# A change to a kernel

A Trainium2 kernel in Tile for eight cores. Each change is traced through the code before it is run; then its result is given, and at the end why.

## The inputs

From the reference program:

~~~python
kernel_name = 'mk_prb_d1_jaxref_r8_33c943'
~~~

The reference program's inputs, by name, type and shape, before any split over the cores:

~~~text
L0_attn_hidden_states: bfloat16 [16, 512, 128]
L0_attn_Wq: bfloat16 [128, 128]
L0_attn_bq: bfloat16 [128]
L0_attn_Wk: bfloat16 [32, 128]
L0_attn_bk: bfloat16 [32]
L0_attn_Wv: bfloat16 [32, 128]
L0_attn_bv: bfloat16 [32]
L0_attn_Wo: bfloat16 [128, 128]
L0_attn_bo: bfloat16 [128]
L0_ffn_w_gate: bfloat16 [352, 128]
L0_ffn_w_up: bfloat16 [352, 128]
L0_ffn_w_down: bfloat16 [128, 352]
~~~

## The kernel

This version passes the check below.

~~~python
import numpy as np
import ml_dtypes
import concourse.bass as bass
from concourse.libnrt import PhysicalAddress, get_dma_mask_from_physical, logical_to_physical_core_id
from concourse import mybir
DT = mybir.dt
F32, BF16, F16, U16, U32 = DT.float32, DT.bfloat16, DT.float16, DT.uint16, DT.uint32
A = mybir.AluOpType
AF = mybir.ActivationFunctionType
AX = mybir.AxisListType.X
SEQ, D, NB = 512, 128, 2
I, IB = 352, 22
EPS = 1e-5
SC = 1.0 / float(np.sqrt(8.0))
BETA = 2.0
DEN_LO = 1e-30
RAW_HI = 75.0 * float(np.sqrt(8.0))
ET = mybir.EngineType
def input_shard_spec():
    return {"L0_attn_hidden_states": (("core_a", "core_b", "hbm"), None, None)}
def _rope_table():
    inv = 1.0 / 10000.0 ** (np.arange(0, 8, 2, dtype=np.float32) / 8)
    pos = np.arange(SEQ, dtype=np.float32)
    ang = pos[:, None] * inv[None, :].astype(np.float32)
    s, c = np.sin(ang), np.cos(ang)
    t = np.concatenate([c, c, -s, s], -1).astype(np.float32)
    return np.ascontiguousarray(t.reshape(128, 4 * 16))
def kernel(tc, ins, outs):
    nc = tc.nc
    dve, act, pool, pe, sync = nc.vector, nc.scalar, nc.gpsimd, nc.tensor, nc.sync
    x_d = ins["L0_attn_hidden_states"]
    W = {k: ins["L0_attn_" + k] for k in ("Wq", "bq", "Wk", "bk", "Wv", "bv", "Wo", "bo")}
    wg_d, wu_d, wd_d = (ins["L0_ffn_w_" + k] for k in ("gate", "up", "down"))
    out_d = outs[0]
    ident_d = nc.inline_tensor(np.eye(128).astype(ml_dtypes.bfloat16), name="c_ident")
    rope_d = nc.inline_tensor(_rope_table(), name="c_rope")
    with (
        tc.tile_pool(name="const", bufs=1) as cp,
        tc.tile_pool(name="work", bufs=2) as wp,
        tc.tile_pool(name="psum", bufs=1, space=bass.MemoryType.PSUM) as pp,
    ):
        recv = cp.tile([128, 8, NB, 4, 128], BF16, name="recv")
        with tc.collective(replica_groups=[list(range(8))], shared_outs=[recv[:]], sems=3) as cc:
            if True:
                emit(tc, cc, cp, wp, pp, recv, nc, dve, act, pool, pe, sync, x_d, W, wg_d, wu_d, wd_d, out_d, ident_d, rope_d)
def emit(tc, cc, cp, wp, pp, recv, nc, dve, act, pool, pe, sync, x_d, W, wg_d, wu_d, wd_d, out_d, ident_d, rope_d):
    def side(shape, dt, name):
        return pp.tile(shape, dt, name=name, tag="side", bufs=2)
    def sring(name, shape=(128, 1024), dt=F32):
        return pp.tile(list(shape), dt, name=name, tag="S", bufs=2)
    ident = cp.tile([128, 128], BF16, name="ident")
    rope = cp.tile([128, 4, 16], F32, name="rope")
    xb = [cp.tile([128, 4, 128], BF16, name=f"xb{b}") for b in range(NB)]
    wq_sb = cp.tile([128, 128], BF16, name="wq_sb")
    wkv_sb = cp.tile([64, 128], BF16, name="wkv_sb")
    wo_sb = cp.tile([128, 128], BF16, name="wo_sb")
    b4 = cp.tile([4, 192], BF16, name="b4")
    bq4 = cp.tile([4, 128], BF16, name="bq4")
    bo1 = cp.tile([1, 128], BF16, name="bo1")
    wgu_sb = cp.tile([88, 8, 128], BF16, name="wgu_sb")
    wd_sb = cp.tile([128, I], BF16, name="wd_sb")
    def ld_x(b):
        sync.dma_start(out=xb[b][:], in_=x_d[b, :, :].rearrange("(p j) d -> p j d", j=4))
    def row4(v):
        return v[:].rearrange("(p n) -> p n", p=1).to_broadcast([4, v.shape[0]])
    warm = cp.tile([128, 1], F32, name="warm")
    dve.memset(warm[:], 0.0)
    act.activation(warm[:], warm[:], AF.Exp)
    ld_x(0)
    sync.dma_start(out=ident[:], in_=ident_d[:, :])
    sync.dma_start(out=wq_sb[:], in_=W["Wq"][:, :])
    sync.dma_start(out=wkv_sb[0:32, :], in_=W["Wk"][:, :])
    sync.dma_start(out=wkv_sb[32:64, :], in_=W["Wv"][:, :])
    sync.dma_start(out=rope[:], in_=rope_d[:, :].rearrange("p (j c) -> p j c", j=4))
    sync.dma_start(out=bq4[:], in_=row4(W["bq"]))
    sync.dma_start(out=b4[:, 128:160], in_=row4(W["bk"]))
    sync.dma_start(out=b4[:, 160:192], in_=row4(W["bv"]))
    sync.dma_start(out=wgu_sb[:, 0:4, :], in_=wg_d[:, :].rearrange("(c p) k -> p c k", p=88))
    sync.dma_start(out=wgu_sb[:, 4:8, :], in_=wu_d[:, :].rearrange("(c p) k -> p c k", p=88))
    ld_x(1)
    sync.dma_start(out=wd_sb[:], in_=wd_d[:, :])
    sync.dma_start(out=wo_sb[:], in_=W["Wo"][:, :])
    sync.dma_start(out=bo1[:], in_=W["bo"][:].rearrange("(p n) -> p n", p=1))
    mhalf = cp.tile([128, 4], F32, name="mhalf")
    cmat = cp.tile([128, 128], F32, name="cmat")
    ones = cp.tile([128, 128], BF16, name="ones")
    ones_f = cp.tile([128, 128], F32, name="ones_f")
    ident16 = cp.tile([128, 128], F16, name="ident16")
    ident4 = cp.tile([128, 128], F32, name="ident4")
    ones_pad = cp.tile([128, 56], BF16, name="ones_pad")
    q_pad = [cp.tile([128, 4, 16, 32], BF16, name=f"q_pad{b}") for b in range(NB)]
    k_pad = [cp.tile([128, 4, 2, 4, 32], BF16, name=f"k_pad{b}") for b in range(NB)]
    vpad = [cp.tile([128, 4, 4, 56], BF16, name=f"vpad{b}") for b in range(NB)]
    def zero(eng, t, pat):
        eng.memset(t.rearrange(pat).bitcast(F32), 0.0)
    pool.memset(mhalf[:], -0.5)
    zero(dve, q_pad[0][:], "p j h d -> p (j h d)")
    dve.memset(cmat[:], BETA / (8.0 * SEQ))
    zero(pool, k_pad[0][:], "p j r g d -> p (j r g d)")
    zero(pool, vpad[0][:], "p j g d -> p (j g d)")
    for r in range(2):
        pool.memset(k_pad[0][:, :, r, r::2, 8:9], 1.0)
    def late_consts():
        zero(pool, q_pad[1][:], "p j h d -> p (j h d)")
        zero(pool, k_pad[1][:], "p j r g d -> p (j r g d)")
        zero(pool, vpad[1][:], "p j g d -> p (j g d)")
        for r in range(2):
            pool.memset(k_pad[1][:, :, r, r::2, 8:9], 1.0)
    wqkvT = cp.tile([128, 192], BF16, name="wqkvT")
    def centre(w, n, nm):
        acc = cp.tile([128, 1], F32, name=f"cacc_{nm}")
        junk = wp.tile([128, 128], BF16, name="cjunk")
        act.activation(junk[0:n, :], w[:], AF.Copy, scale=-1.0 / D, accum_out=acc[0:n, :])
        act.activation(w[:], w[:], AF.Identity, bias=acc[0:n, :])
    woT = cp.tile([128, 128], BF16, name="woT")
    def prep_wo():
        ps = side([128, 128], BF16, "wops")
        wop = wp.tile([128, 128], BF16, name="wop")
        dve.tensor_copy(
            wop[:].rearrange("p (r a c) -> p a r c", r=2, a=2), wo_sb[:].rearrange("p (a r c) -> p a r c", r=2, a=2)
        )
        pe.transpose(ps[:], wop[:], ident[:])
        dve.tensor_copy(woT[:], ps[:])
    brow4 = cp.tile([4, 4, 192], BF16, name="brow4")
    def prep_bias():
        act.copy(
            b4[:, 0:128].rearrange("p (h g d) -> p g h d", g=4, h=4), bq4[:].rearrange("p (g h d) -> p g h d", g=4, h=4)
        )
        for j in range(4):
            act.activation(brow4[:, j, :], b4[:], AF.Copy, scale=ident4[0:4, j : j + 1])
    wguT = cp.tile([128, 2, 352], F16, name="wguT")
    wdT = cp.tile([128, 3, 128], BF16, name="wdT")
    def grid_v(a, shape, nm):
        v = wp.tile(shape, F32, name=f"v_{nm}", tag="wv", bufs=3)
        dve.tensor_scalar(v[:].bitcast(U32), a.bitcast(U32), 0x7F800000, 0x00400000, A.bitwise_and, A.bitwise_or)
        dve.tensor_scalar(v[:], v[:], 1.5, float(2**22), A.max, A.mult)
        return v
    def grid_q(a, v):
        pool.tensor_tensor(a, a, v[:], A.add)
        pool.tensor_tensor(a, a, v[:], A.subtract)
    def wscale(src, shape_b, nm, mulfin):
        bm = wp.tile(shape_b, F32, name=f"bm_{nm}", tag="wbm")
        dve.tensor_reduce(bm[:], src, AX, A.max, apply_absolute_value=True)
        s = wp.tile(shape_b, F32, name=f"s_{nm}", tag="wsc")
        dve.tensor_scalar(s[:], bm[:], 1.0 / 6.0, 1e-12, A.mult, A.max)
        r = wp.tile(shape_b, F32, name=f"r_{nm}", tag="wr")
        dve.reciprocal(r[:], s[:])
        dve.tensor_scalar(r[:], r[:], 1.0 - 2.0**-21, None, A.mult)
        if mulfin != 1.0:
            dve.tensor_scalar(s[:], s[:], mulfin, None, A.mult)
        return s, r
    wq16, wst = {}, {}
    def w_scale(w):
        if w == "d":
            src, n, nb = wd_sb[:].rearrange("p (b i) -> p b i", i=16), 128, IB
        else:
            src, n, nb = wgu_sb[:, 4 * w : 4 * w + 4, :].rearrange("p c (b i) -> p (c b) i", i=16), 88, 32
        s, r = wscale(src, [n, nb], f"w{w}", 0.5 if w == "d" else 1.0)
        a = wp.tile([n, nb, 16], F32, name="wa", tag="wa", bufs=3)
        pool.tensor_tensor(a[:], src, r[:].unsqueeze(2).to_broadcast([n, nb, 16]), A.mult)
        wst[w] = (a, s, n, nb)
    def w_v(w):
        a, s, n, nb = wst[w]
        v = grid_v(a[:], [n, nb, 16], f"w{w}")
        grid_q(a[:], v)
        if w == "d":
            wq = wp.tile([128, 352], BF16, name="wdq", tag="wdq")
            o = wq[:].rearrange("p (i b) -> p b i", b=IB)
        else:
            wq = wp.tile([88, 4, 128], F16, name="wq16", tag="wq16")
            o = wq[:].rearrange("p c (b i) -> p (c b) i", i=16)
        pool.tensor_tensor(o, a[:], s[:].unsqueeze(2).to_broadcast([n, nb, 16]), A.mult)
        wq16[w] = wq
    def w_tr(w):
        ps = side([128, 352], F16, "wgps")
        for c in range(4):
            pe.transpose(ps[:, 88 * c : 88 * c + 88], wq16[w][:, c, :], ident16[0:88, 0:88])
        dve.tensor_copy(wguT[:, w, :].rearrange("p (i b) -> p i b", b=IB), ps[:].rearrange("p (b i) -> p i b", i=16))
    def wd_tr():
        ps = side([128, 3, 128], BF16, "wdps")
        for c, n in enumerate((128, 128, 96)):
            pe.transpose(ps[0:n, c, :], wq16["d"][:, 128 * c : 128 * c + n], ident[:])
        dve.tensor_copy(wdT[:, 0:2, :], ps[:, 0:2, :])
        dve.tensor_copy(wdT[0:96, 2, :], ps[0:96, 2, :])
    st = [dict() for _ in range(NB)]
    now = [0]
    def front(b, fast):
        S = st[b]
        xps = side([128, 512], BF16, "xps")
        for j in range(4):
            pe.transpose(xps[:, 128 * j : 128 * j + 128], xb[b][:, j, :], ident[:])
        stats = wp.tile([128, 4, 6], F32, name="stats")
        mv = cp.tile([128, 4, 2], F32, name=f"mv{b}")
        for j in range(4):
            dve.bn_stats(stats[:, j, :], xb[b][:, j, :])
        for j in range(4):
            dve.bn_aggr(mv[:, j, :], stats[:, j, :])
        ve = wp.tile([128, 4], F32, name="ve")
        dve.tensor_scalar(ve[:], mv[:, :, 1], EPS, None, A.add)
        rstd = cp.tile([128, 4], F32, name=f"rstd{b}")
        pool.tensor_tensor(rstd[:], ve[:], mhalf[:], A.pow)
        sd = wp.tile([128, 4], BF16, name="sd")
        pool.tensor_tensor(sd[:], ve[:], rstd[:], A.mult)
        rp = wp.tile([128, 4, 16], F32, name="rp")
        pool.tensor_tensor(rp[:], rope[:], rstd[:].unsqueeze(2).to_broadcast([128, 4, 16]), A.mult)
        S.update(mv=mv, rstd=rstd)
        if fast:
            dve.tensor_copy(ident4[:], ident[:])
            centre(wq_sb, 128, "q")
        xT = wp.tile([128, 512], BF16, name="xT")
        (act.copy if fast else dve.tensor_copy)(xT[:], xps[:])
        if fast:
            centre(wkv_sb, 64, "kv")
            ps = side([128, 192], BF16, "wps")
            pe.transpose(ps[:, 0:128], wq_sb[:], ident[:])
            pe.transpose(ps[:, 128:192], wkv_sb[:], ident[0:64, 0:64])
            act.copy(
                wqkvT[:, 0:128].rearrange("p (h g d) -> p g h d", g=4, h=4),
                ps[:, 0:128].rearrange("p (g h d) -> p g h d", g=4, h=4),
            )
            act.copy(wqkvT[:, 128:192], ps[:, 128:192])
            prep_bias()
            xcentre(b)
            xq_a(b)
            pool.tensor_copy(ident16[:], ident[:])
            late_consts()
        yield
        yield
        yield
        yield
        sps = side([4, 128], BF16, "sps4")
        pe.transpose(sps[:], sd[:], ident[:])
        sdT = wp.tile([4, 128], BF16, name="sdT")
        (act.copy if fast else dve.tensor_copy)(sdT[:], sps[:])
        yield
        yield
        if fast:
            t = sring("qkvps", (128, 4, 256))
            parts = [(t, 0, 4)]
        else:
            parts = [(None, 0, 2), (None, 2, 2)]
        t1 = wp.tile([128, 4, 20, 8], BF16, name="t1")
        t2 = wp.tile([128, 4, 20, 8], BF16, name="t2")
        for t, j0, nj in parts:
            if t is None:
                t = side([128, 2, 256], F32, "qkvps1")
            for j in range(nj):
                pe.matmul(
                    t[:, j, 0:192], xT[:, 128 * (j0 + j) : 128 * (j0 + j) + 128], wqkvT[:], start=(j % 2 == 0),
                    stop=False, skip_group_check=True,
                )
            for j in range(nj):
                pe.matmul(
                    t[:, j, 0:192], sdT[:], brow4[:, j0 + j, :], start=False, stop=(j % 2 == 1), skip_group_check=True
                )
            js = slice(j0, j0 + nj)
            qk = t[:, :, 0:160].rearrange("p j (h d) -> p j h d", d=8)
            for lo, hi in ((16, 20), (0, 16)) if fast else ((0, 20),):
                n = hi - lo
                dve.tensor_tensor(
                    t1[:, js, lo:hi, :], qk[:, :, lo:hi, :], rp[:, js, 0:8].unsqueeze(2).to_broadcast([128, nj, n, 8]),
                    A.mult,
                )
                for o in range(2):
                    dve.tensor_tensor(
                        t2[:, js, lo:hi, 4 * o : 4 * o + 4], qk[:, :, lo:hi, 1 - o :: 2],
                        rp[:, js, 8 + 4 * o : 12 + 4 * o].unsqueeze(2).to_broadcast([128, nj, n, 4]), A.mult,
                    )
                if fast and lo:
                    k_add(b, t1, t2, dve)
            if fast:
                for j in range(4):
                    act.activation(
                        vpad[b][:, j, :, 24:32], t[:, j, 160:192].rearrange("p (g d) -> p g d", d=8), AF.Copy,
                        scale=rstd[:, j : j + 1],
                    )
            else:
                dve.tensor_tensor(
                    vpad[b][:, js, :, 24:32], t[:, :, 160:192].rearrange("p j (g d) -> p j g d", d=8),
                    rstd[:, js].unsqueeze(2).unsqueeze(2).to_broadcast([128, nj, 4, 8]), A.mult,
                )
            yield
            yield
            yield
        if not fast:
            k_add(b, t1, t2, dve)
        dve.tensor_tensor(q_pad[b][:, :, :, 0:8], t1[:, :, 0:16, :], t2[:, :, 0:16, :], A.add)
        yield
        yield
        yield
        ss = wp.tile([128, 4, 20], F32, name="ss")
        kps = side([128, 4], F32, "kps")
        kr = wp.tile([128, 4], F32, name="kr")
        for r in range(2):
            dve.tensor_reduce(
                ss[:, :, 16 + r : 20 : 2], k_pad[b][:, :, r, r::2, 0:8], AX, A.add, apply_absolute_value=True
            )
        for j in range(4):
            pe.matmul(kps[:], cmat[:], ss[:, j, 16:20], start=(j == 0), stop=(j == 3))
        kT = cp.tile([128, 2, 512], BF16, name=f"kT{b}")
        qT = cp.tile([128, 4, 512], BF16, name=f"qT{b}")
        for r in range(2):
            kq = side([128, 512], BF16, "kTps")
            for j in range(4):
                pe.transpose(kq[:, 128 * j : 128 * j + 128], k_pad[b][:, j, r, :, :], ident[:])
            (act.copy if fast else dve.tensor_copy)(kT[:, r, :], kq[:])
            yield
        dve.tensor_reduce(ss[:, :, 0:16], q_pad[b][:, :, :, 0:8], AX, A.add, apply_absolute_value=True)
        dve.tensor_scalar(kr[:], kps[:], -1.0, None, A.mult)
        dve.tensor_tensor(
            q_pad[b][:, :, :, 8].rearrange("p j (h g) -> p j h g", g=4),
            ss[:, :, 0:16].rearrange("p j (h g) -> p j h g", g=4),
            kr[:].unsqueeze(1).unsqueeze(1).to_broadcast([128, 4, 4, 4]),
            A.mult,
        )
        S.update(kT=kT, qT=qT)
        yield
        yield
        yield
        for h in range(4):
            q_tr(b, h, act.copy if fast and h % 2 else dve.tensor_copy)
            yield
            yield
    def k_add(b, t1, t2, eng):
        for r in range(2):
            eng.tensor_tensor(
                k_pad[b][:, :, r, r::2, 0:8], t1[:, :, 16 + r : 20 : 2, :], t2[:, :, 16 + r : 20 : 2, :], A.add
            )
    def q_tr(b, h, cpy):
        qT = st[b]["qT"]
        ps = side([128, 512], BF16, "qTps")
        for j in range(4):
            pe.transpose(
                ps[:, 128 * j : 128 * j + 128], q_pad[b][:, j, 4 * h : 4 * h + 4, :], ident[:]
            )
        cpy(qT[:, h, :], ps[:])
    def mk_units(b):
        u = [(0, (h,), 0, 512) for h in range(4)]
        if b == 0:
            return u + [(j, (h,), 0, 512) for j in range(1, 4) for h in range(4)]
        for lo in (0, 256):
            u += [(j, (2 * hp, 2 * hp + 1), lo, 256) for j in range(1, 4) for hp in range(2)]
        return u
    units = [mk_units(b) for b in range(NB)]
    NSPEC = 7
    def s_mm(b, n, g, o):
        S = st[b]
        j, hs, lo, w = units[b][n]
        p0 = 64 * (g // 2)
        r = S["qT"][p0 : p0 + 64, hs[0] : hs[0] + len(hs), lo : lo + w]
        pe.matmul(
            o, S["kT"][p0 : p0 + 64, g % 2, 128 * j : 128 * j + 128], r, start=True, stop=True, tile_position=(p0, 0)
        )
    def pv(b, n, g, P):
        j, hs, lo, w = units[b][n]
        half, gg = g % 2, g // 2
        bank = st[b]["XY"][half]
        nq, dq = (gg, 2 + gg) if half == 0 else (2 + gg, gg)
        last = n == len(units[b]) - 1
        for i, h in enumerate(hs):
            o = 24 - 8 * h
            for pos, wgt in ((nq, vpad[b][:, j, g, o : o + 32]), (dq, ones_pad[:, o : o + 32])):
                pe.matmul(
                    bank[32 * pos : 32 * pos + 32, lo : lo + w], wgt, P[:, i * w : i * w + w], start=(n == 0), stop=last,
                    skip_group_check=True, tile_position=(0, 32 * pos),
                )
    halves = [(b, n, half) for b in range(NB) for n in range(len(units[b])) for half in range(2)]
    def attention():
        pend = []
        def flush(k):
            for _ in range(min(k, len(pend))):
                b, n, half, P = pend.pop(0)
                if n == 0 and half == 0:
                    st[b]["XY"] = [pp.tile([128, 512], F32, name=f"{nm}{b}", tag=nm) for nm in "XY"]
                for gg in range(2):
                    pv(b, n, 2 * gg + half, P[:, 512 * gg : 512 * gg + 512])
        def s_half(k):
            b, n, half = halves[k]
            t = sring("sps")
            for gg in range(2):
                s_mm(b, n, 2 * gg + half, t[:, 512 * gg : 512 * gg + 512])
            return t
        cur = s_half(0)
        for k, (b, n, half) in enumerate(halves):
            P = wp.tile([128, 1024], BF16, name="P", tag="P", bufs=10)
            act.activation(P[:], cur[:], AF.Exp, scale=SC)
            pend.append((b, n, half, P))
            nxt = s_half(k + 1) if k + 1 < len(halves) else None
            while pend[0][0] != b:
                flush(1)
            late = b == 1 and n < 3
            if late:
                if len(pend) > 6:
                    flush(1)
            else:
                flush(max(0, min(2, len(pend) - 1)))
            cur = nxt
            if n == NSPEC - 1 and half == 1:
                flush(len(pend))
                repair(b, k + 1, cur)
            yield k
        flush(len(pend))
        yield len(halves)
    def check_high(b):
        S = st[b]
        sq = wp.tile([128, 4, 20, 8], BF16, name="sq")
        for r in range(2):
            kk = k_pad[b][:, :, r, r::2, 0:8]
            pool.tensor_tensor(sq[:, :, 16 + r : 20 : 2, :], kk, kk, A.mult)
        pool.tensor_tensor(sq[:, :, 0:16, :], q_pad[b][:, :, :, 0:8], q_pad[b][:, :, :, 0:8], A.mult)
        yield
        s2 = wp.tile([128, 4, 20], F32, name="s2")
        dve.tensor_reduce(s2[:], sq[:], AX, A.add)
        km = wp.tile([128, 4], F32, name="km")
        dve.tensor_reduce(km[:], s2[:, :, 16:20].rearrange("p j g -> p g j"), AX, A.max)
        yield
        ps = side([128, 128], F32, "kmps")
        pe.transpose(ps[0:4, :], km[:], ident4[:])
        kx = wp.tile([4, 4], F32, name="kx")
        dve.tensor_reduce(kx[:, 0:1], ps[0:4, :], AX, A.max)
        dve.tensor_scalar(kx[:], ident4[0:4, 0:4], kx[:, 0:1], None, A.mult)
        yield
        ps2 = side([128, 4], F32, "kmps2")
        pe.matmul(ps2[:], ones_f[0:4, :], kx[:], start=True, stop=True)
        k2 = wp.tile([128, 4], F32, name="k2")
        dve.tensor_scalar(k2[:], ps2[:], 1.02, None, A.mult)
        u2 = wp.tile([128, 4, 16], F32, name="u2")
        dve.tensor_tensor(
            u2[:].rearrange("p j (h g) -> p j h g", g=4),
            s2[:, :, 0:16].rearrange("p j (h g) -> p j h g", g=4),
            k2[:].unsqueeze(1).unsqueeze(1).to_broadcast([128, 4, 4, 4]),
            A.mult,
        )
        c2 = wp.tile([128, 4, 16], F32, name="c2")
        dve.tensor_scalar(c2[:], q_pad[b][:, :, :, 8], -1.0, RAW_HI, A.mult, A.add)
        dve.tensor_tensor(c2[:], c2[:], c2[:], A.mult)
        dve.tensor_tensor(u2[:], u2[:], c2[:], A.is_gt)
        fl = cp.tile([128, 2], F32, name=f"fl{b}")
        dve.tensor_reduce(fl[:, 0:1], u2[:].rearrange("p j h -> p (j h)"), AX, A.max)
        S["fl"] = fl
        yield
    def check_low(b):
        S = st[b]
        mn = wp.tile([128, 1], F32, name="mn")
        dve.tensor_reduce(mn[64:128, :], S["XY"][0][64:128, :], AX, A.min)
        dve.tensor_reduce(mn[0:64, :], S["XY"][1][0:64, :], AX, A.min)
        dve.tensor_scalar(S["fl"][:, 1:2], mn[:], DEN_LO, None, A.is_lt)
    def check_flag(b):
        S = st[b]
        ps = side([1, 2], F32, "flps")
        pe.matmul(ps[:], ones_f[:, 0:1], S["fl"][:], start=True, stop=True)
        m = wp.tile([1, 1], F32, name="flm")
        dve.tensor_reduce(m[:], ps[:], AX, A.max)
        fi = cp.tile([1, 1], DT.int32, name=f"fi{b}")
        dve.tensor_scalar(fi[:], m[:], 1.0, None, A.min)
        S["fi"] = fi
    def repair(b, k, cur):
        S = st[b]
        r = nc.values_load(S["fi"][0:1, 0:1], engines=(ET.PE, ET.Activation, ET.DVE), min_val=0, max_val=1)
        with tc.If(r != 0):
            mx = wp.tile([128, 4, 16], F32, name="mx", bufs=1)
            for j in range(4):
                for h in range(4):
                    for g in range(4):
                        ps = side([128, 512], F32, "mxps")
                        pe.matmul(
                            ps[:], S["qT"][32 * g : 32 * g + 8, h, 128 * j : 128 * j + 128],
                            S["kT"][32 * g : 32 * g + 8, g % 2, :], start=True, stop=True, tile_position=(32 * g, 0),
                        )
                        dve.tensor_reduce(mx[:, j, 4 * h + g : 4 * h + g + 1], ps[:], AX, A.max)
            dve.tensor_scalar(q_pad[b][:, :, :, 8], mx[:], -1.0, None, A.mult)
            for h in range(4):
                q_tr(b, h, dve.tensor_copy)
            for n in range(NSPEC):
                for g in range(4):
                    ps = side([128, 512], F32, "redo")
                    s_mm(b, n, g, ps[:])
                    P = wp.tile([128, 512], BF16, name="Pr")
                    act.activation(P[:], ps[:], AF.Exp, scale=SC)
                    pv(b, n, g, P[:])
            bb, n, half = halves[k]
            for gg in range(2):
                s_mm(bb, n, 2 * gg + half, cur[:, 512 * gg : 512 * gg + 512])
    def evacuate(b, lo, w):
        S = st[b]
        X, Y = S["XY"]
        sl = slice(lo, lo + w)
        den = wp.tile([128, w], F32, name="den", tag=f"den{w}")
        num = wp.tile([128, w], F32, name="num", tag=f"num{w}")
        dve.tensor_copy(den[0:64, :], X[64:128, sl])
        dve.tensor_copy(num[0:64, :], X[0:64, sl])
        dve.tensor_copy(den[64:128, :], Y[0:64, sl])
        dve.tensor_copy(num[64:128, :], Y[64:128, sl])
        return den, num
    def ctx(b, lo, w, dn, eng):
        S = st[b]
        den, num = dn
        cT = wp.tile([128, w], BF16, name="cT", tag=f"cT{w}")
        for o in range(0, w, 128):
            dve.reciprocal(den[:, o : o + 128], den[:, o : o + 128])
            eng.tensor_tensor(cT[:, o : o + 128], num[:, o : o + 128], den[:, o : o + 128], A.mult)
        S[f"cT{lo}"] = cT
    def grid16(a, shape, nm):
        v = wp.tile(shape, F16, name=f"v16_{nm}", tag=f"v16_{nm}")
        dve.tensor_scalar(v[:].bitcast(U16), a.bitcast(U16), 0x7C00, 0x0200, A.bitwise_and, A.bitwise_or)
        dve.tensor_scalar(v[:], v[:], 1.5, 512.0, A.max, A.mult)
        t = wp.tile(shape, F16, name=f"t16_{nm}", tag=f"t16_{nm}")
        dve.tensor_tensor(t[:], a, v[:], A.add)
        dve.tensor_tensor(t[:], t[:], v[:], A.subtract)
        return t
    def xcentre(b):
        S = st[b]
        xc = wp.tile([128, 4, 128], F32, name="xc")
        for j in range(4):
            dve.tensor_scalar(xc[:, j, :], xb[b][:, j, :], S["mv"][:, j, 0:1], None, A.subtract)
        x4 = xc[:].rearrange("p j (b i) -> p j b i", i=16)
        bm = wp.tile([128, 4, 8], F32, name="xbm")
        dve.tensor_reduce(bm[:], x4, AX, A.max, apply_absolute_value=True)
        S.update(x4=x4, bm=bm)
    def xq_a(b):
        S = st[b]
        rstd, x4, bm = S["rstd"], S["x4"], S["bm"]
        rb = rstd[:].unsqueeze(2).to_broadcast([128, 4, 8])
        s = wp.tile([128, 4, 8], F32, name="xs")
        pool.tensor_tensor(s[:], bm[:], rb, A.mult)
        dve.tensor_scalar(s[:], s[:], 1.0 / 6.0, 1e-12, A.mult, A.max)
        r = wp.tile([128, 4, 8], F32, name="xr")
        dve.reciprocal(r[:], s[:])
        pool.tensor_tensor(r[:], r[:], rb, A.mult)
        a = wp.tile([128, 4, 8, 16], F32, name="xa")
        pool.tensor_tensor(a[:], x4, r[:].unsqueeze(3).to_broadcast([128, 4, 8, 16]), A.mult)
        S.update(xa=a, xs=s)
    def xq_v(b):
        S = st[b]
        a, s = S["xa"], S["xs"]
        v = grid_v(a[:], [128, 4, 8, 16], "x")
        grid_q(a[:], v)
        xq = wp.tile([128, 4, 8, 16], F16, name="xq")
        pool.tensor_tensor(xq[:], a[:], s[:].unsqueeze(3).to_broadcast([128, 4, 8, 16]), A.mult)
        S["xq"] = xq
    def xq_tr(b):
        S = st[b]
        ps = side([128, 512], F16, "xqps")
        for j in range(4):
            pe.transpose(ps[:, 128 * j : 128 * j + 128], S["xq"][:, j, :, :].rearrange("p b i -> p (b i)"), ident16[:])
        xqT = wp.tile([128, 512], F16, name="xqT")
        dve.tensor_copy(xqT[:], ps[:])
        S["xqT"] = xqT
    def gate_up(b, j):
        S = st[b]
        if j == 0:
            S["h2"] = wp.tile([128, 4, 352], F32, name="h2")
        if now[0] in (12, 44):
            yield
        gp = side([128, 352], F32, "gps")
        xT = S["xqT"][:, 128 * j : 128 * j + 128]
        pe.matmul(gp[:], xT, wguT[:, 0, :], start=True, stop=True)
        yield
        th = wp.tile([128, 352], F32, name="th")
        act.activation(th[:], gp[:], AF.Tanh, scale=0.5)
        up = side([128, 352], F32, "ups")
        pe.matmul(up[:], xT, wguT[:, 1, :], start=True, stop=True)
        dve.scalar_tensor_tensor(th[:], th[:], 1.0, gp[:], A.add, A.mult)
        dve.tensor_tensor(S["h2"][:, j, :], th[:], up[:], A.mult)
        yield
    def h_scale(b, j0, nj):
        S = st[b]
        h2 = S["h2"][:, j0 : j0 + nj, :]
        if j0 == 0:
            S["hq"] = wp.tile([128, 4, 352], BF16, name="hq")
        bm = wp.tile([128, nj, IB], F32, name="hbm")
        dve.tensor_reduce(bm[:], h2.rearrange("p j (i b) -> p j b i", b=IB), AX, A.max, apply_absolute_value=True)
        s = wp.tile([128, nj, IB], F32, name="hs")
        dve.tensor_scalar(s[:], bm[:], 1.0 / 6.0, 2e-12, A.mult, A.max)
        r = wp.tile([128, nj, IB], F32, name="hr")
        dve.reciprocal(r[:], s[:])
        a = wp.tile([128, nj, 352], F16, name="ha")
        pool.tensor_tensor(
            a[:].rearrange("p j (i b) -> p j i b", b=IB),
            h2.rearrange("p j (i b) -> p j i b", b=IB),
            r[:].unsqueeze(2).to_broadcast([128, nj, 16, IB]),
            A.mult,
        )
        sb = wp.tile([128, nj, IB], BF16, name="hsb")
        dve.tensor_copy(sb[:], s[:])
        S[f"ha{j0}"] = (a, sb)
    def h_v(b, j0, nj):
        S = st[b]
        a, sb = S[f"ha{j0}"]
        q = grid16(a[:], [128, nj, 352], "h")
        pool.tensor_tensor(
            S["hq"][:, j0 : j0 + nj, :].rearrange("p j (i b) -> p j i b", b=IB),
            q[:].rearrange("p j (i b) -> p j i b", b=IB),
            sb[:].unsqueeze(2).to_broadcast([128, nj, 16, IB]),
            A.mult,
        )
    def hq_tr(b, c):
        S = st[b]
        if c == 0:
            S["hqT"] = wp.tile([128, 3, 512], BF16, name="hqT")
        n = (128, 128, 96)[c]
        ps = side([128, 512], BF16, "hqps")
        for j in range(4):
            pe.transpose(ps[0:n, 128 * j : 128 * j + 128], S["hq"][:, j, 128 * c : 128 * c + n], ident[:])
        dve.tensor_copy(S["hqT"][0:n, c, :], ps[0:n, :])
    out_sb = [cp.tile([128, 4, 128], BF16, name=f"out_sb{b}") for b in range(NB)]
    def final_base(b, js):
        S = st[b]
        ps = side([128, 4, 128], F32, "fps")
        for j in js:
            mm = lambda l, r, s=False: pe.matmul(ps[:, j, :], l, r, start=s, stop=False, skip_group_check=True)
            mm(ident[:], xb[b][:, j, :], j == js[0])
            mm(ones[0:1, :], bo1[:])
            for c, n in enumerate((128, 128, 96)):
                mm(S["hqT"][0:n, c, 128 * j : 128 * j + 128], wdT[0:n, c, :])
        return ps
    def final_wo(b, js, ps, cpy):
        cT = st[b][f"cT{128 * js[0]}"]
        for i, j in enumerate(js):
            pe.matmul(
                ps[:, j, :], cT[:, 128 * i : 128 * i + 128], woT[:], start=False, stop=(j == js[-1]), skip_group_check=True
            )
        cpy(out_sb[b][:, js[0] : js[-1] + 1, :], ps[:, js[0] : js[-1] + 1, :])
    def send(b, js, sem):
        jl, jh = js[0], js[-1] + 1
        for arm in tc.SwitchCoreId([ET.Pool], n=256):
            rank = arm.logical % 8
            dst = logical_to_physical_core_id(arm.logical - rank, arm.node_id_4)
            to = PhysicalAddress.from_phys(dst, node_id=arm.node_id_4)
            mask = get_dma_mask_from_physical(arm.pa.phys, dst)
            cc.remote_dma(
                recv[:, rank, b, jl:jh, :], out_sb[b][:, jl:jh, :], remote_sem=cc.sems[sem], pid=to.pnc,
                routing_id=to.rid, dma_engine_mask=mask,
            )
            if rank == 0:
                total = 0
                for r in range(8):
                    src = logical_to_physical_core_id(arm.logical + r, arm.node_id_4)
                    total += bin(get_dma_mask_from_physical(src, dst)).count("1")
                cc.wait_inc(cc.sems[sem], total, acquire=[recv[:, :, b, jl:jh, :]])
    pid = sync.partition_id()
    def store(b, js):
        jl, jh = js[0], js[-1] + 1
        dst = out_d[:, :, :].rearrange("(r b) (p j) d -> b p r j d", b=NB, j=4)[b]
        with tc.If(pid == 0):
            for r in (0, 4):
                sync.dma_start(
                    out=dst[:, r : r + 4, jl:jh, :].rearrange("p r j d -> p r (j d)"),
                    in_=recv[:, r : r + 4, b, jl:jh, :].rearrange("p r j d -> p r (j d)"),
                )
    def chain_ffn():
        xq_v(0)
        w_scale(0)
        yield 1
        w_scale(1)
        yield 4
        w_v(0)
        xq_tr(0)
        yield 2
        w_v(1)
        yield 5
        w_tr(0)
        yield 5
        w_tr(1)
        yield 1
        for j in range(4):
            yield from gate_up(0, j)
            if j == 1:
                h_scale(0, 0, 2)
        h_v(0, 0, 2)
        h_scale(0, 2, 2)
        yield 1
        xcentre(1)
        yield 2
        h_v(0, 2, 2)
        xq_a(1)
        yield 3
        xq_v(1)
        w_scale("d")
        for c in range(3):
            yield 1
            hq_tr(0, c)
        yield 1
        w_v("d")
        xq_tr(1)
        yield 2
        for j in range(4):
            yield from gate_up(1, j)
            if j == 1:
                h_scale(1, 0, 2)
                wd_tr()
        h_v(1, 0, 2)
        h_scale(1, 2, 2)
        yield 3
        h_v(1, 2, 2)
    def chain_b():
        yield
        yield from check_high(0)
        yield from front(1, False)
        prep_wo()
        yield
        yield from check_high(1)
    def steps(gen):
        for v in gen:
            for _ in range(v or 1):
                yield
    with tc.manual_schedule():
        for _ in front(0, True):
            pass
    tc.no_sync_barrier()
    dve.memset(ones_f[:], 1.0)
    dve.memset(ones[:], 1.0)
    dve.memset(ones_pad[:], 0.0)
    dve.memset(ones_pad[:, 24:32], 1.0)
    with tc.manual_schedule(engines={ET.PE, ET.Activation}):
        chains = [steps(chain_b()), steps(chain_ffn())]
        A_js, B_js = [0, 1], [2, 3]
        dn = {}
        for k in attention():
            if k in (9, 41):
                check_low(k // 32)
            if k in (11, 43):
                check_flag(k // 32)
            if k == 33:
                dn[0] = evacuate(0, 0, 512)
            if k == 36:
                ctx(0, 0, 512, dn[0], pool)
            if k == 46:
                fin0 = final_base(0, range(4))
            if k == 47:
                final_wo(0, range(4), fin0, dve.tensor_copy)
                send(0, range(4), 0)
                store(0, range(4))
            if k == 54:
                dn[1] = evacuate(1, 0, 256)
                ctx(1, 0, 256, dn[1], dve)
            if k in (51, 53, 55):
                hq_tr(1, (k - 51) // 2)
            if k == 57:
                finA = final_base(1, A_js)
            if k == 59:
                final_wo(1, A_js, finA, dve.tensor_copy)
                send(1, A_js, 1)
                store(1, A_js)
            if k == 61:
                finB = final_base(1, B_js)
            now[0] = k
            for c in chains:
                next(c, None)
        for c in chains:
            for _ in c:
                pass
        dn[2] = evacuate(1, 256, 256)
        ctx(1, 256, 256, dn[2], dve)
        final_wo(1, B_js, finB, act.copy)
        send(1, B_js, 2)
        store(1, B_js)
~~~

## The check

Each version is built for the chip and then run in the instruction-level simulator with its race detector on. The run must end, and the outputs must be finite and agree with the reference within bounds. A version can fail by a data race, a semaphore race, a deadlock, NaN or inf, wrong values, a read of memory that it has not written, or a refusal by the build. The simulator fills memory that was never written with NaN and refuses most reads of bytes that still belong to an earlier tile. Tile gives a tile its slot at its first write; tiles of one tag take their slots in the order in which the code first writes them, while other ready work may be reordered; a deadlock over slots is found when the kernel is built.

## Change 1, to the kernel above

~~~diff
--- before.py
+++ after.py
@@ -712,7 +712,7 @@
     dve.memset(ones[:], 1.0)
     dve.memset(ones_pad[:], 0.0)
     dve.memset(ones_pad[:, 24:32], 1.0)
-    with tc.manual_schedule(engines={ET.PE, ET.Activation}):
+    with tc.manual_schedule():
         chains = [steps(chain_b()), steps(chain_ffn())]
         A_js, B_js = [0, 1], [2, 3]
         dn = {}
~~~

### Trace

1. The diff has one hunk. `with tc.manual_schedule(engines={ET.PE, ET.Activation}):` becomes `with tc.manual_schedule():` around the main loop and tail. No buffer, tag, shape, index or semaphore is edited. What changes is which queues keep written order: before, PE and Activation; after, presumably every engine, so DVE, Pool and SP as well. The argumentless form already wraps `front(0, True)`.

2. Does written order alone break data dependencies? Each value is written before it is read in the text, for example `fl` at k=4 and `check_flag(0)` at k=11. Data edges point forward, so they close. Slot edges remain: a tile's first write waits for readers of an older tile, and those readers may be written later on a queue that is now fixed.

3. PSUM space: `S` holds two tiles of 4 KiB per partition (4 banks), `X` and `Y` take one bank each, and `side` has two one-bank slots. The Trainium skill's PSUM page gives 8 banks, so the total is exactly 8, unchanged.

4. `X`/`Y` have one slot each. Is X1 written before X0 is read? Batch 0 ends at k=31, and k=32 flushes its leftovers. Batch 1 accumulates while `late` holds: pend is 1 at k=32 and 6 at k=37. At k=38, n=3, pend is 7 and two are flushed, which writes X1. `evacuate(0, 0, 512)` is written at k=33. This closes.

5. `side` has two slots shared by all helpers. Which tiles stay live across a yield? In `front`, `kps` is written by `pe.matmul(kps[:], cmat[:], ...)` and read only by `dve.tensor_scalar(kr[:], kps[:], -1.0, None, A.mult)`, after both `kTps` trips and their yields. In `gate_up`, `gp` crosses a yield before `th` and the `scalar_tensor_tensor` read it. Do they overlap?

6. Count chain_b, one yield per k. k=0 is the bare yield. `check_high(0)` takes k=1..4. `front(1, False)` starts at k=5, with its four yields at 5..8. `sps4` is at k=9 (yields 9,10). The first `qkvps1` is at k=11 (11..13), the second at k=14 (14..16). `k_add` and the `q_pad` add are at k=17 (17..19). At k=20 come `kps`, `kTps` r=0 and its copy. At k=21 comes `kTps` r=1. At k=22 comes `kr`.

7. Count chain_ffn. k=0 does `xq_v(0)`; k=1 does `w_scale(1)` and holds 1..4; k=5 does `w_v(0)` and `xq_tr(0)` (5,6); k=7 does `w_v(1)` (7..11); k=12 does `w_tr(0)` (12..16); k=17 does `w_tr(1)`. `gate_up(0,0)` writes `gp` at k=18 and `up` at k=19. `gate_up(0,1)` writes `gp` at k=20 and `up` at k=21. The extra yield at `now[0] in (12, 44)` does not fire here.

8. Slots at k=20, chain_b first: `kps` takes one slot, `kTps` r=0 the other, and its DVE copy frees that. Then chain_ffn's `gp` takes the freed slot. At the end of k=20, `kps` and `gp` hold both.

9. At k=21 chain_b's `pe.transpose(kq[...])` for r=1 is next and needs a slot. `kps` is freed by `kr`, on DVE, written at k=22. `gp` is freed only after `dve.scalar_tensor_tensor(th[:], th[:], 1.0, gp[:], A.add, A.mult)`, written later at k=21. Both follow, on DVE, the r=1 copy `dve.tensor_copy` into `kT[:, 1, :]` (`fast` is False), which needs the transpose.

10. Could anything break the ring? Before the change, DVE was free: `kr` needs only `kps`, so it could run before the r=1 copy and release the slot to PE. Now DVE order puts it behind the copy. `up` cannot help, since it is later on PE. Nor does running `th` early on Activation help, as `gp` still has a DVE reader. The cycle is: transpose waits for a slot, slot waits for `kr` or the `scalar_tensor_tensor`, those wait for the copy, the copy waits for the transpose.

11. The fast front is unaffected: no other chain runs there, so `kps` plus one `kTps` fits two slots.

12. Races gain nothing from a stricter order, and no operand changes. The slot cycle at k=20..21 does not depend on timing, only on written order, and is met while the schedule is built. The remaining doubt is whether the argumentless form covers DVE; narrowing by `engines=` indicates that it does. Forecast: a deadlock over the `side` slots, found at build.

Verdict before the run: it deadlocks (chance of passing: 4 in 100).

### Result

The version deadlocked.

~~~text
concourse.bass_interp.DeadlockException: Deadlock detected!
Tile kTps_1092 (needed by I-1093, InstMatmult from kernel.py::305) is waiting for a slot of tag 'side' of pool 'psum' (bufs=2); all of that tag's slots are held by gps_1081, kps_1065.
If the tiles on a line above must be live at the same time, raise bufs= for their tag or give some of them another tag.
Core 0, ins I-1094, InstMatmult from kernel.py::305 deadlocked waiting for instruction I-1093, InstMatmult from kernel.py::305 to start in instruction I-1094
Core 0, ins I-1095, InstMatmult from kernel.py::305 deadlocked waiting for instruction I-1094, InstMatmult from kernel.py::305 to start in instruction I-1095
Core 0, ins I-1097, InstTensorCopy from kernel.py::306 deadlocked waiting for instruction I-1094, InstMatmult from kernel.py::305 to complete in instruction I-1097
Core 0, ins I-1097, InstTensorCopy from kernel.py::306 deadlocked waiting for instruction I-1096, InstMatmult from kernel.py::305 to complete in instruction I-1097
Core 0, ins I-1097, InstTensorCopy from kernel.py::306 deadlocked waiting for instruction I-1095, InstMatmult 
~~~

## Trying a fix

Steps 9 and 10 found this fault: `kTps_1092` is the r=1 transpose tile, `kps_1065` and `gps_1081` hold both `side` slots, and I-1097 is the copy before `kr`. The repair must write `kr` ahead of the `kTps` loop, so that `kps` no longer crosses a yield.

~~~diff
--- before.py
+++ after.py
@@ -298,4 +298,5 @@
         for j in range(4):
             pe.matmul(kps[:], cmat[:], ss[:, j, 16:20], start=(j == 0), stop=(j == 3))
+        dve.tensor_scalar(kr[:], kps[:], -1.0, None, A.mult)
         kT = cp.tile([128, 2, 512], BF16, name=f"kT{b}")
         qT = cp.tile([128, 4, 512], BF16, name=f"qT{b}")
@@ -307,5 +308,4 @@
             yield
         dve.tensor_reduce(ss[:, :, 0:16], q_pad[b][:, :, :, 0:8], AX, A.add, apply_absolute_value=True)
-        dve.tensor_scalar(kr[:], kps[:], -1.0, None, A.mult)
         dve.tensor_tensor(
             q_pad[b][:, :, :, 8].rearrange("p j (h g) -> p j h g", g=4),
~~~

`kr` now precedes both `kTps` copies on DVE, so `kps` is released at k=20 and the r=1 transpose has a slot beside `gp`. The tightest place left is k=46: `fps` and `gp` fill `side` when `up` is due, but the `scalar_tensor_tensor` that frees `gp` waits for `th`, not for `up`. No space is added and the values stay the same. A hidden ordering fault on Pool or SP around the sends is the remaining risk. Chance of passing: 86 in 100.

The patched version passed the check.

The pass confirms that the early `kr` breaks the ring. The sends and stores were not tested alone, and the patched version was not run on a chip. The patch cures the fault and keeps every engine ordered. It has one cost in `front(0, True)`, where the `kTps` copies run on Activation: the DVE reduce into `ss[:, :, 0:16]` now stands behind `kr`, and so waits for the `kps` matmuls, which it did not need before. In `front(1, False)` the DVE copies behind `kr` wait for transposes that follow those matmuls on PE anyway. "The repair must write `kr` ahead of the `kTps` loop" is too strong: between the r=0 copy and the r=1 copy also frees `kps` in time.

## Why change 1 failed

A slot is freed only when its tile's last use, here a read, is done. When all slots of a tag are held, at least one of them must be freed by readers that do not follow, on an ordered queue, an instruction that depends on the tile waiting for the slot. Here neither `kps` nor `gp` met this. The rule comes from the code and the message. Before the change DVE was not held to written order, so either pending reader could run ahead of the copy.

On a chip. The build stops while the instructions are being ordered, so no program exists and nothing reaches a chip.

The trace in hindsight. The forecast of the change and its cause were right; steps 8 to 10 decide it and hold. Steps 1 and 12 inferred that the argumentless form orders DVE too, and the message is consistent with that. Step 12 names no second fault, and the pass of the patched version shows none behind the first.

To carry over. When a change makes a further engine follow written order, check, for each small slot ring that is full when a new tile is due, that at least one held slot is freed by readers that are not written after, on an ordered engine, an instruction that depends on the waiting tile.
